# A change to a kernel

A Trainium2 kernel in raw Bass. Each change is traced through the code before it is run; then its result is given, and at the end why.

## The kernel

This version passes the check below. Parts that the changes do not touch are left out, as marked.

~~~python
from contextlib import ExitStack
import numpy as np
import concourse.bass as bass
from concourse import mybir
F32 = mybir.dt.float32
F16 = mybir.dt.float16
I32 = mybir.dt.int32
ALU = mybir.AluOpType
ACT = mybir.ActivationFunctionType
AX_X = mybir.AxisListType.X
NB, NT, NG = 4, 8, 4
T = NB * NT
N = NB * NT * NG
AHI, BHI, ALO, BLO = range(4)
WMA, WMB, WQA, WQB, WIN = 0, 1024, 1536, 2048, 2304
FSLOTS, RING, AHEAD = 4, 16, 2
LEAD, XSLOTS = 3, 5
# ... lines 18 to 28 left out
ORDER = tile_order()
LAST_OF = [max(t for t in range(T) if ORDER[t][0] == b) for b in range(NB)]
def where(n):
    return (*ORDER[n // NG], n % NG)
# ... lines 33 to 35 left out
def sections(n):
    both = n + 2 * AHEAD < N
# ... lines 38 to 43 left out
def turned_places():
    at, over = [], []
# ... lines 46 to 54 left out
def turned_at(m, n, lo, hi):
    return m.FTL[:, lo:hi] if n == N - 1 else m.FT[:, FT_AT[n] * 1024 + lo:FT_AT[n] * 1024 + hi]
# ... lines 57 to 63 left out
GROUPS = turn_groups()
GROUP_OF = {u: z for z, us in enumerate(GROUPS) for u in us}
def parts_place(u):
    z = GROUP_OF[u]
# ... lines 68 to 81 stand in the diff
    return off, [(0, cut)] + ([(cut, w)] if w > cut else [])
def wide(i):
# ... lines 84 to 93 left out
    return n + AHEAD < N - 1 and early(n + AHEAD)
def key_slot(b, i):
# ... lines 96 to 104 stand in the diff
    def wait_ge(self, sem, value):
        if value > self.met.get(id(sem), 0):
            self.eng.wait_ge(sem, value)
            self.met[id(sem)] = value
class Memory:
    def __init__(self, ctx, nc):
        self.nc = nc
        start = at = (nc.sbuf_base + 31) // 32 * 32
        self.place = {}
        def own(name, shape, dt=F32):
            nonlocal at
            self.place[name] = at
            t = self.over(name, name, 0, shape, dt)
            n = 2 if dt == F16 else 4
            for k in shape[1:]:
# ... lines 120 to 131 stand in the diff
        self.wdl = own("wdl", [128, 4, 384], F16)
        self.wfh = own("wfh", [128, 4, 512], F16)
        self.wfl = own("wfl", [128, 4, 512], F16)
        self.X = own("X", [128, XSLOTS, 512])
# ... lines 136 to 141 left out
        self.CC = own("CC", [128, 2, 2, 256], F16)
        self.KR = own("KR", [128, 4, 64])
        self.nwk = own("nwk", [128, 64])
        self.P = own("P", [128, 4, 1024])
        self.F = own("F", [128, FSLOTS, 2048], F16)
# ... lines 147 to 158 stand in the diff
        self.fw = over("fw", "WO", 2048, [128, 4, 512])
        self.fr = over("fr", "WO", 4096, [128, 4, 512])
        self.tv = over("tv", "V", 1024, [128, NG, 256])
        self.ua = over("ua", "P", 0, [128, 2048])
# ... lines 163 to 172 left out
        self.rows = over("rows", "WO", 7168, [1, 448])
# ... lines 174 to 179 left out
        at = 0
# ... lines 181 to 196 left out
        self.sm = bit("sm", [128, 8])
# ... lines 198 to 208 left out
        self.sq = bit("sq", [128, 2])
        self.sqp = bit("sqp", [128, 2])
# ... lines 211 to 218 stand in the diff
        self.pW = [banks[0][:, 0:512], banks[0][:, 512:1024], banks[1][:, 0:512], banks[1][:, 512:1024]]
    def over(self, name, base, at, shape, dt=F32):
        return self.nc.alloc_sbuf_tensor_at(name, shape, dt, offset=self.place[base] + 4 * at)
class Sems:
    def __init__(self, ctx, nc):
        def sem(name):
            return ctx.enter_context(nc.semaphore(name))
        def sems(name, n):
            return [sem(f"{name}{i}") for i in range(n)]
        self.ld_ident, self.ld_norm, self.ld_down = sem("ld_ident"), sem("ld_norm"), sem("ld_down")
        self.ld_ffn, self.ld_rope = sem("ld_ffn"), sem("ld_rope")
# ... lines 230 to 236 stand in the diff
        self.norms, self.scale, self.sc, self.sco = sem("norms"), sem("scale"), sem("sc"), sem("sco")
        self.wdh, self.wdl = sem("wdh"), sem("wdl")
        self.tern = sem("tern")
        self.ft, self.wfh, self.wfl = sem("ft"), sem("wfh"), sem("wfl")
        self.st, self.bn, self.ln, self.rms = sem("st"), sem("bn"), sem("ln"), sem("rms")
        self.lnr, self.rmr, self.rs = sem("lnr"), sem("rmr"), sem("rs")
        self.xn, self.xh, self.xl, self.xg, self.xq = sem("xn"), sem("xh"), sem("xl"), sem("xg"), sem("xq")
        self.dm, self.fm, self.cr, self.od, self.ss = sem("dm"), sem("fm"), sem("cr"), sem("od"), sem("ss")
        self.ch, self.cl, self.k0, self.kr, self.kp, self.kh, self.kl = (
            sem("ch"), sem("cl"), sem("k0"), sem("kr"), sem("kp"), sem("kh"), sem("kl"))
        self.kvs, self.wt, self.we, self.wk, self.wm, self.wom = (
            sem("kvs"), sem("wt"), sem("we"), sem("wk"), sem("wm"), sem("wom"))
# ... lines 249 to 255 stand in the diff
        self.ft_in = sems("ft_in", FSLOTS)
        self.pv, self.yh, self.yl, self.c, self.acc = sem("pv"), sem("yh"), sem("yl"), sem("c"), sem("acc")
# ... lines 258 to 265 left out
def fold_ready(s, *user):
    k, x = FOLDS[max(FOLD_NO[user] - 4, 0)]
    if FOLD_NO[user] < 4:
        return s.const, 1
    return ((s.we, 2 * k + x + 1), (s.we, 2 * k + x + 1), (s.wk, k + 1), (s.wpl, 2 * k + x - 2), (s.wpl, 2 * k + x - 2))[x]
def output_bank(m, o):
# ... lines 272 to 292 stand in the diff
    def __init__(self, e, m, s):
        self.e, self.m, self.s = e, m, s
# ... lines 295 to 321 left out
class TensorQueries:
    def __init__(self, e, m, s):
        self.e, self.m, self.s = e, m, s
    def up_ready(self, n):
# ... lines 326 to 328 left out
        elif n:
            e.wait_ge(s.ql, n)
    def up_half(self, n, h):
        m, (t, g) = self.m, divmod(n, NG)
        self.up_ready(n)
        at = WMB + 128 * h
# ... lines 335 to 379 left out
def tensor_prologue(e, m, s, tiles, queries):
    ident = m.ident[:, :]
    def sums(lo, hi, bank=m.pO):
# ... lines 383 to 429 left out
    e.eng.matmul(m.pO[:, 64:128], m.ones[0:1, :], m.rows[:, 384:448], start=True, stop=True).then_inc(s.rows, 1)
# ... lines 431 to 469 left out
    e.wait_ge(s.ropeq, NG)
# ... lines 471 to 474 left out
def tensor_attention(e, m, s, tiles, queries):
    def outputs(o):
# ... lines 477 to 483 left out
        at = (h // 2) * 128
        e.eng.matmul(output_bank(m, o), m.tv[:, k, at:at + 128], m.wo[:, o, :], start=True, stop=True).then_inc(s.wom, 1)
    def score(n, h):
        b, i, g = where(n)
        u = 4 * n + h
        off, cuts = score_cuts(u)
# ... lines 490 to 497 stand in the diff
            e.wait_ge(s.wfl, 4)
        for lo, hi in cuts:
            o, keys = m.pS[u % 2][:, off + lo:off + hi], slice(base + lo, base + hi)
            e.eng.matmul(o, qh, m.K[:, AHI, keys], start=True, stop=False)
            e.eng.matmul(o, qh, m.K[:, ALO, keys], start=False, stop=False)
            e.eng.matmul(o, ql, m.K[:, AHI, keys], start=False, stop=False)
            e.eng.matmul(o, qp, m.K[:, BHI, keys], start=False, stop=False)
            op = e.eng.matmul(o, qp, m.K[:, BLO, keys], start=False, stop=True)
# ... lines 506 to 520 stand in the diff
                e.eng.matmul(o, qh, K[:, ALO, keys], start=False, stop=False)
                e.eng.matmul(o, ql, K[:, AHI, keys], start=False, stop=False)
                e.eng.matmul(o, qp, K[:, BHI, keys], start=False, stop=False)
                if not halved(n, p):
                    op = e.eng.matmul(o, qp, K[:, BLO, keys], start=False, stop=True)
# ... lines 526 to 533 stand in the diff
                    if hi == cuts[-1][1]:
                        op.then_inc(s.s, 1)
    downs = ffns = 0
# ... lines 537 to 543 stand in the diff
            e.wait_ge(s.cr, downs)
            e.wait_ge(s.od, ffns)
        else:
# ... lines 547 to 571 stand in the diff
            e.eng.matmul(o, vh, lo, start=False, stop=False)
            op = e.eng.matmul(o, vl, hi, start=False, stop=stop)
        return op
# ... lines 575 to 590 stand in the diff
        e.wait_ge(s.yl, n + 1 + (p if n == N - 1 else 0))
        if g == 0 and p == 0:
            e.wait_ge(s.wol, 16)
            if n:
                e.wait_ge(s.acc, n // NG)
# ... lines 596 to 598 left out
        for h in (2 * p, 2 * p + 1):
            yh, yl = m.YH[:, n % 2, h * 128:h * 128 + 128], m.YL[:, n % 2, h * 128:h * 128 + 128]
# ... lines 601 to 613 left out
    for n in range(N - 1):
# ... lines 615 to 619 left out
        for q in range(4):
# ... lines 621 to 645 left out
            if q == 1 and (g == 3 and t + LEAD < T or g == 0 and t + LEAD - 1 < T):
                e.wait_ge(s.yl, n)
# ... lines 648 to 664 left out
class ScalarTiles:
    def __init__(self, e, m, s):
        self.e, self.m, self.s = e, m, s
    def copy(self, dst, src, scale=1.0):
        return self.e.eng.activation(dst, src, ACT.Copy, scale=scale)
    def root(self, dst, src, eps, done, t):
        e, m = self.e, self.m
        e.eng.activation(dst, src, ACT.Ln, bias=m.eps[:, eps:eps + 1]).then_inc(done, 1)
        e.wait_ge(done, 2 * t + 1)
        e.eng.activation(dst, dst, ACT.Exp, scale=-0.5).then_inc(done, 1)
    def ln_root(self, t):
        e, m, s = self.e, self.m, self.s
        e.wait_ge(s.bn, t + 1)
        e.wait_ge(s.const, 4)
# ... lines 679 to 686 left out
    def norm(self, t):
        e, m, s = self.e, self.m, self.s
        e.wait_ge(s.ln, t + 1)
        if t:
            e.wait_ge(s.xl, t)
# ... lines 692 to 694 left out
    def x_hi(self, t):
# ... lines 696 to 699 left out
        self.copy(m.XS[:, 0, :], m.XN[:, :]).then_inc(s.xh, 1)
    def down_out(self, t, bank):
# ... lines 702 to 705 left out
        self.copy(m.CR[:, :], bank[:, 0:384], m.IV[:, 0:1]).then_inc(s.cr, 1)
# ... lines 707 to 711 left out
        for j, (lo, hi) in enumerate(((0, 192), (192, 320), (320, 384))):
# ... lines 713 to 716 left out
    def parts_hi(self, t):
        e, m, s = self.e, self.m, self.s
        e.wait_ge(s.rms, t + 1)
# ... lines 720 to 726 stand in the diff
    def __init__(self, e, m, s):
        self.e, self.m, self.s = e, m, s
# ... lines 729 to 741 stand in the diff
    def square(src, col, done, p=128, scale=1.0, junk=m.JK):
# ... lines 743 to 751 left out
        e.eng.activation(dst, src, ACT.Square, scale=scale, accum_out=m.SQ[0:p, col:col + 1]).then_inc(done[0], 1)
        squared = done
    def turned(k):
        for x in range(2):
            e.wait_ge(s.wt, 3 * k + x + 1)
            if k >= 2:
                e.wait_ge(s.wm, 2 * k - 3 + x)
            copy(m.tq[k % 2][x][:, :], fold_bank(m, k, x)).then_inc(s.we, 1)
    def products_out(k):
# ... lines 761 to 764 left out
        copy(W[:, WMA:WMA + 512], fold_bank(m, k, 3), m.sq[:, 0:1]).then_inc(s.wph, 1)
        e.wait_ge(s.wm, 2 * k + 2)
        copy(W[64:128, WMB:WMB + 512], fold_bank(m, k, 4)[64:128, :], m.sq[64:128, 1:2]).then_inc(s.wph, 1)
        if k:
            e.wait_ge(s.wpl, 2 * k)
        copy(m.tmp[0:64, :], fold_bank(m, k, 4)[0:64, :], m.sq[0:64, 1:2]).then_inc(s.wph, 1)
    def rotary_out():
        e.wait_ge(s.ld_pb, 32)
        e.wait_ge(s.sc, 1)
        copy(m.WM[:, :, WQA:WQA + 256], m.pa[:, :, :], m.sqp[:, 0:1]).then_inc(s.wrh, 1)
        copy(m.WM[64:128, :, WQB:WQB + 256], m.pbw[64:128, :, :], m.sqp[64:128, 1:2]).then_inc(s.wrh, 1)
        copy(m.tmq[0:64, :, :], m.pbw[0:64, :, :], m.sqp[0:64, 1:2]).then_inc(s.wrh, 1)
# ... lines 777 to 782 left out
    def load_row(lo, hi, src):
        e.eng.dma_start(m.rows[:, lo:hi], src.rearrange("(a n) -> a n", a=1)).then_inc(s.ld_norm, 16)
# ... lines 785 to 789 left out
    e.eng.dma_start(m.ident[:, :], A["ident"]).then_inc(s.ld_ident, 16)
    tiles.ln_root(0)
    e.eng.dma_start(m.ua[:, :], A["Wq_up"][0:128, :]).then_inc(s.ld_ua, 16)
    e.eng.dma_start(m.ub[0:64, :], A["Wq_up"][128:192, :]).then_inc(s.ld_ub, 16)
# ... lines 794 to 798 left out
    copy(m.wdh[:, :, :], m.wd[:, :, :], m.AL[:, 0:1]).then_inc(s.wdh, 1)
# ... lines 800 to 834 left out
    for c in range(4):
        e.wait_ge(s.ft, c + 1)
        copy(m.wfh[:, c, :], fold_bank(m, "f", c), m.fsc[:, :]).then_inc(s.wfh, 1)
# ... lines 838 to 847 left out
def scalar_attention(e, m, s, A, out, tiles, queries):
    def copy(dst, src, scale=1.0):
        return e.eng.activation(dst, src, ACT.Copy, scale=scale)
    def exponent(u):
        w = columns(u)
        e.wait_ge(s.mk, u + 1)
        e.eng.activation(m.P[:, u % 4, 0:w], m.P[:, u % 4, 0:w], ACT.Exp, bias=m.nm[:, u % 8:u % 8 + 1], scale=-1.0,
                         accum_out=m.sm[:, u % 8:u % 8 + 1]).then_inc(s.ex, 1)
    def scaled_hi(u):
        w = columns(u)
        slot, z, at = parts_place(u)
        e.wait_ge(s.rc, u + 1)
        if z >= FSLOTS:
            e.wait_ge(s.ft_in[slot], 16 * (z // FSLOTS))
        copy(m.F[:, slot, at:at + w], m.P[:, u % 4, 0:w], m.rc[:, u % 8:u % 8 + 1]).then_inc(s.fh, 1)
    def values_hi(n):
# ... lines 864 to 874 stand in the diff
        e.eng.dma_start(m.X[:, t % XSLOTS, :], rows(A["x"], t)).then_inc(
            s.ld_x[t % XSLOTS], 16)
    def store_out(t):
        e.wait_ge(s.acc, t + 1)
        if t:
            e.wait_ge(s.st_o, 16 * t)
        e.eng.dma_start(rows(out, t), m.X[:, t % XSLOTS, :]).then_inc(s.st_o, 16)
    def store_half(k):
        e.wait_ge(s.acc, T + k)
# ... lines 884 to 890 stand in the diff
        e.wait_ge(s.wom, o + 1)
        copy(m.WO[:, k, 0, 512 * h:512 * h + 512], output_bank(m, o), m.AL[:, 4:5]).then_inc(s.woh, 1)
    e.wait_ge(s.wrl, 2)
    e.wait_ge(s.kvs, 1)
    e.wait_ge(s.wt, 3 * NG)
# ... lines 896 to 944 left out
    e.wait_ge(s.st_o, 16 * (T + 1))
class VectorTiles:
# ... lines 947 to 958 left out
        self.link(e.eng.scalar_tensor_tensor(out=v[3], in0=v[2], scalar=-0.5, in1=v[2], op0=ALU.mult, op1=ALU.mult))
# ... lines 960 to 962 left out
        e.eng.scalar_tensor_tensor(out=v[4], in0=v[0], scalar=1.5, in1=v[2], op0=ALU.add, op1=ALU.mult).then_inc(done, 1)
    def stats(self, t):
        e, m, s = self.e, self.m, self.s
        e.wait_ge(s.ld_x[t % XSLOTS], 16 * (t // XSLOTS + 1))
# ... lines 967 to 978 left out
        e.eng.scalar_tensor_tensor(out=m.NM[:, :], in0=m.MV[:, 0:1], scalar=-1.0, in1=m.SM[:, 4:5],
                                   op0=ALU.mult, op1=ALU.mult).then_inc(s.ln, 1)
    def x_signs(self, t):
# ... lines 982 to 989 left out
        e.eng.scalar_tensor_tensor(out=m.XS[:, 2, :], in0=m.XN[:, :], scalar=-0.33, in1=m.XG[:, :],
                                   op0=ALU.is_lt, op1=ALU.subtract).then_inc(s.xq, 1)
# ... lines 992 to 998 left out
    def parts_lo(self, t):
# ... lines 1000 to 1003 left out
        if t:
# ... lines 1005 to 1011 stand in the diff
        e.eng.scalar_tensor_tensor(out=m.CC[:, 0, 1, 0:192], in0=m.CR[:, 0:192], scalar=r[0],
                                   in1=m.CC[:, 0, 0, 0:192], op0=ALU.mult, op1=ALU.subtract)
        e.eng.scalar_tensor_tensor(out=m.CC[:, 1, 1, 0:128], in0=m.CR[:, 192:320], scalar=r[1],
                                   in1=m.CC[:, 1, 0, 0:128], op0=ALU.mult, op1=ALU.subtract).then_inc(s.cl, 1)
    def ffn_out(self, t, bank):
# ... lines 1017 to 1019 left out
        X = m.X[:, t % XSLOTS, :]
        e.eng.scalar_tensor_tensor(out=X, in0=bank, scalar=m.IV[:, 2:3], in1=X,
                                   op0=ALU.mult, op1=ALU.add).then_inc(s.od, 1)
class VectorQueries:
    def __init__(self, e, m, s):
        self.e, self.m, self.s = e, m, s
    def rotate(self, n):
# ... lines 1027 to 1032 left out
        if n:
            e.wait_ge(s.pl, n)
        e.eng.tensor_tensor(m.R1[:, :, :], src, tab(0, 0, 64), ALU.mult)
        e.eng.tensor_tensor(m.R2[:, :, 0:32], src[:, :, 32:64], tab(1, 0, 32), ALU.mult)
        e.eng.tensor_tensor(m.R2[:, :, 32:64], src[:, :, 0:32], tab(1, 32, 64), ALU.mult).then_inc(s.ropeq, 1)
# ... lines 1038 to 1045 stand in the diff
        link(e.eng.tensor_tensor(m.B[:, dst], src, m.goal[:, dst], ALU.mult))
        settle()
# ... lines 1048 to 1052 left out
    def half(dst, src):
# ... lines 1054 to 1064 left out
    def lower(out, src, scale, hi, done):
        e.eng.scalar_tensor_tensor(out=out, in0=src, scalar=scale, in1=hi, op0=ALU.mult,
                                   op1=ALU.subtract).then_inc(done, 1)
    def feed_forward(x):
        e.wait_ge(s.ld_ffn, 32)
        if x == 1:
            e.wait_ge(s.tern, 1)
            e.eng.scalar_tensor_tensor(out=m.fw[:, :, :], in0=m.fw[:, :, :], scalar=0.2, in1=m.tern[:, :, :],
                                       op0=ALU.is_gt, op1=ALU.subtract).then_inc(s.tern, 1)
# ... lines 1074 to 1081 left out
        link(e.eng.scalar_tensor_tensor(out=junk, in0=src, scalar=m.wq[0:64, 1:2], in1=src, op0=ALU.mult, op1=ALU.mult,
                                        accum_out=m.SQ[0:64, col:col + 1]))
# ... lines 1084 to 1086 left out
    def turned(k):
        e.wait_ge(s.wt, 3 * k + 3)
# ... lines 1089 to 1100 left out
    e.wait_ge(s.rows, 1)
# ... lines 1102 to 1104 left out
    e.wait_ge(s.const, 1)
    e.eng.scalar_tensor_tensor(out=m.rows[:, 0:64], in0=m.rows[:, 384:448], scalar=1.0, in1=m.rows[:, 384:448],
                               op0=ALU.mult, op1=ALU.mult, accum_out=m.SQ[0:1, 1:2]).then_inc(s.kp_sq, 1)
# ... lines 1108 to 1116 left out
    e.eng.scalar_tensor_tensor(out=m.wdl[:, :, :], in0=m.wd[:, :, :], scalar=m.AL[:, 0:1], in1=m.wdh[:, :, :],
                               op0=ALU.mult, op1=ALU.subtract).then_inc(s.wdl, 1)
# ... lines 1119 to 1138 left out
    link(e.eng.scalar_tensor_tensor(out=m.G[:, 12:13], in0=m.B[:, 7:8], scalar=2.5 / 14, in1=m.B[:, 6:7],
                                    op0=ALU.mult, op1=ALU.add))
# ... lines 1141 to 1155 left out
    e.wait_ge(s.wrh, 1)
    lower(m.WM[:, :, WQA + 256:WQA + 512], m.pa[:, :, :], m.sqp[:, 0:1], m.WM[:, :, WQA:WQA + 256], s.wrl)
    e.wait_ge(s.wrh, 3)
# ... lines 1159 to 1177 left out
    for c in range(4):
        e.wait_ge(s.wfh, c + 1)
        e.eng.scalar_tensor_tensor(out=m.wfl[:, c, :], in0=fold_bank(m, "f", c), scalar=m.fsc[:, :], in1=m.wfh[:, c, :],
                                   op0=ALU.mult, op1=ALU.subtract).then_inc(s.wfl, 1)
# ... lines 1182 to 1192 left out
    settle()
    powers(slice(4, 5), m.G[:, 14:15])
# ... lines 1195 to 1210 stand in the diff
        e.wait_ge(s.sm, u + 1)
        if u >= 8:
            e.wait_ge(s.fl, u - 7)
        e.eng.reciprocal(m.rc[:, u % 8:u % 8 + 1], m.sn[:, u % 8:u % 8 + 1]).then_inc(s.rc, 1)
    def scaled_lo(u):
        w, lo = columns(u), blocks_wide(u)
        slot, _, at = parts_place(u)
        e.wait_ge(s.fh, u + 1)
        e.eng.scalar_tensor_tensor(out=m.F[:, slot, at + lo:at + lo + w], in0=m.P[:, u % 4, 0:w],
                                   scalar=m.rc[:, u % 8:u % 8 + 1], in1=m.F[:, slot, at:at + w],
# ... lines 1221 to 1233 stand in the diff
        e.wait_ge(s.od, t + 1)
        e.eng.scalar_tensor_tensor(out=X, in0=m.pO, scalar=m.invo[:, :], in1=X,
                                   op0=ALU.mult, op1=ALU.add).then_inc(s.acc, 1)
    def accumulate_half(k):
        X = m.X[:, (T - 1) % XSLOTS, 256 * k:256 * k + 256]
        e.wait_ge(s.c, N)
        e.wait_ge(s.od, T)
        e.eng.scalar_tensor_tensor(out=X, in0=m.pO[:, 256 * k:256 * k + 256], scalar=m.invo[:, :], in1=X,
                                   op0=ALU.mult, op1=ALU.add).then_inc(s.acc, 1)
    def outputs_lo(o):
        k, h = divmod(o, 4)
        W = m.WO[:, k, :, 512 * h:512 * h + 512]
        e.wait_ge(s.woh, o + 1)
# ... lines 1247 to 1254 stand in the diff
    for u in range(4 * AHEAD):
        maximum(u)
# ... lines 1257 to 1265 left out
        if u == 3:
            tiles.stats(3)
# ... lines 1268 to 1273 stand in the diff
        first = broad or g <= 1
        for p in range(2):
# ... lines 1276 to 1313 left out
            if t + LEAD - 1 < T and (g, p) == (0, 0 if t else 1):
# ... lines 1315 to 1320 stand in the diff
                tiles.ln(t + LEAD)
            if t + LEAD < T and (g, p) == (2, 0):
# ... lines 1323 to 1327 left out
class PoolTiles:
    def __init__(self, e, m, s):
        self.e, self.m, self.s = e, m, s
    def x_lo(self, t):
        e, m, s = self.e, self.m, self.s
        e.wait_ge(s.xh, t + 1)
        e.eng.tensor_tensor(m.XS[:, 1, :], m.XN[:, :], m.XS[:, 0, :], ALU.subtract).then_inc(s.xl, 1)
# ... lines 1335 to 1341 stand in the diff
        e.eng.tensor_tensor(k2[:, 0:32], k0[:, 32:64], m.rope[:, i, 1, 0:32], ALU.mult)
        e.eng.tensor_tensor(k2[:, 32:64], k0[:, 0:32], m.rope[:, i, 1, 32:64], ALU.mult).then_inc(s.kr, 1)
        e.wait_ge(s.kr, t + 1)
        e.eng.tensor_tensor(k3, k1, k2, ALU.add).then_inc(s.kp, 1)
    def keys(self, t):
        e, m, s = self.e, self.m, self.s
        twice = m.KR[:, 3, :].unsqueeze(1).to_broadcast([128, 2, 64])
        hi, lo = (m.CC[:, 1, a, 128:256].rearrange("p (a n) -> p a n", a=2) for a in range(2))
        e.wait_ge(s.kp, t + 1)
        e.wait_ge(s.cl, t + 1)
        e.eng.tensor_copy(hi, twice).then_inc(s.kh, 1)
# ... lines 1353 to 1369 stand in the diff
    def rotated(self, n):
        e, m, s = self.e, self.m, self.s
        e.wait_ge(s.ropeq, n + 1)
        e.eng.tensor_tensor(m.R1[:, :, :], m.R1[:, :, :], m.R2[:, :, :], ALU.add).then_inc(s.ropea, 1)
# ... lines 1374 to 1381 stand in the diff
    for k, v in enumerate((LN_EPS, RMS_EPS)):
        e.eng.memset(m.eps[:, k:k + 1], v).then_inc(s.const, 1)
    e.eng.memset(m.goal[:, 0:8], 2.0 ** 15).then_inc(s.const, 1)
    e.wait_ge(s.const, 5)
    e.eng.memset(m.goal[:, 1:2], 16.0).then_inc(s.const, 1)
    e.eng.memset(m.goal[:, 3:4], 2.0 ** 15 / 14).then_inc(s.const, 1)
    e.eng.memset(m.bits[:, :].bitcast(I32), EXPONENT).then_inc(s.const, 1)
# ... lines 1389 to 1396 stand in the diff
    e.eng.dma_start(m.pbw[0:64, :, :], pe_v[128:192, :, :]).then_inc(s.ld_pb, 16)
# ... lines 1398 to 1400 left out
    outputs.load(1)
# ... lines 1402 to 1423 stand in the diff
        if u >= 8:
# ... lines 1425 to 1443 stand in the diff
                    tiles.rotate_keys(t + LEAD - 1)
                elif (g, p) == (1, 1):
# ... lines 1446 to 1453 stand in the diff
    def turn_x(self, t):
        e, m, s = self.e, self.m, self.s
        e.wait_ge(s.xh, t + 1)
        e.wait_ge(s.xl, t + 1)
# ... lines 1458 to 1467 left out
    def keep(self, t):
        e, m, s = self.e, self.m, self.s
        b, i = ORDER[t]
        at = key_slot(b, i)
        e.wait_ge(s.ch, t + 1)
        e.wait_ge(s.cl, t + 1)
# ... lines 1474 to 1490 stand in the diff
        self.dram = A["Wo"].rearrange("(h v) n -> v h n", v=128)
    def load(self, c):
        e, m, s = self.e, self.m, self.s
        e.eng.dma_start(m.wo[:, 4 * c:4 * c + 4, :], self.dram[:, 4 * c:4 * c + 4, :]).then_inc(s.ld_wo[c], 16)
def sync_prologue(e, m, s, A, tiles, outputs):
    def load_x(t):
        e.eng.dma_start(m.X[:, t, :], rows(A["x"], t)).then_inc(s.ld_x[t], 16)
    load_x(0)
    for lo, n, w in ((0, 192, "Wq_down"), (192, 128, "Wkv_down"), (320, 64, "Wk_pe")):
# ... lines 1500 to 1509 stand in the diff
    load_x(3)
    tiles.keep(0)
    tiles.turn_x(1)
def sync_attention(e, m, s, tiles, outputs):
    def turn_queries(n):
# ... lines 1515 to 1522 stand in the diff
            return
        n, h = divmod(GROUPS[z][0], 4)
        w = 128 * (where(n)[1] + 1)
# ... lines 1526 to 1531 stand in the diff
            e.wait_ge(s.pv, JBASE[FT_OVER[n] + 1])
        e.eng.dma_start_transpose(out=turned_at(m, n, at, at + end).rearrange("p (c q) -> p c q", q=128),
                                  in_=m.F[:, slot, 0:end]).then_inc(s.ft_in[slot], 16)
# ... lines 1535 to 1539 left out
    e.wait_ge(s.wom, 16)
# ... lines 1541 to 1600 left out
def constants():
# ... lines 1602 to 1604 left out
    rope = np.stack([np.concatenate([cos, cos], 1), np.concatenate([-sin, sin], 1)], 1).astype(np.float32)
    k = np.arange(128)
    mask = np.where(k[None, :] > k[:, None], np.float32(-3.0e38), np.float32(0)).astype(np.float32)
# ... lines 1608 to 1623 left out
~~~

## The check

Each version is built for the chip and then run in the instruction-level simulator with its race detector on. The run must end, and the outputs must be finite and agree with the reference within bounds. A version can fail by a data race, a semaphore race, a deadlock, NaN or inf, wrong values, a read of memory that it has not written, or a refusal by the build. The simulator fills memory that was never written with NaN and refuses most reads of bytes that still belong to an earlier tile.

## Change 1, to the kernel above

~~~diff
--- before.py
+++ after.py
@@ -68,14 +68,18 @@
     return z % FSLOTS, z, (u - GROUPS[z][0]) * 256 * (where(u // 4)[1] + 1)
 def whole(n):
     return n < 2 * NG or n + 2 * AHEAD >= N
-def side(u):
-    return u % 4 // 2
+def row_block(u):
+    return 2 * (u % 2) + u % 4 // 2
 def blocks_wide(u):
     return 128 * (where(u // 4)[1] + 1)
 def columns(u):
-    return blocks_wide(u) - (64 if side(u) == 0 and not whole(u // 4) else 0)
-def mask_end(u):
-    return 1088 if side(u) == 0 and whole(u // 4) else 1024
+    return blocks_wide(u) - 96 + 32 * row_block(u)
+def gap_end(u):
+    if whole(u // 4):
+        return blocks_wide(u)
+    return columns(u) + (32 if row_block(u) % 2 == 0 else 0)
+def gaps_before(u):
+    return sum(gap_end(v) > columns(v) for v in range(u))
 def score_cuts(u):
     off, w = (128 if where(u // 4)[1] == 4 else 0), columns(u)
     cut = min(512 - off, w)
@@ -96,9 +100,7 @@
     return b % 2 * NT + i
 def rows(dram, t):
     b, i = ORDER[t]
-    return by_places(dram[b, i * 128:i * 128 + 128, :])
-def by_places(dram):
-    return dram.rearrange("(a k) n -> k a n", a=2)
+    return dram[b, i * 128:i * 128 + 128, :]
 class Engine:
     def __init__(self, eng):
         self.eng, self.met = eng, {}
@@ -120,12 +122,11 @@
                 n *= k
             at += n
             return t
-        self.mask = own("mask", [128, 1088])
+        self.mask = own("mask", [128, 1024])
         self.rope = own("rope", [128, NT, 2, 64])
         self.WM = own("WM", [128, NG, WIN], F16)
         self.WO = own("WO", [128, NG, 2, 2048], F16)
         self.K = own("K", [128, 4, 2048], F16)
-        self.KT = own("KT", [128, 4, 128], F16)
         self.V = own("V", [128, 2 * NT, 2, 128], F16)
         self.C = own("C", [128, 2, 4, 128], F16)
         self.wdh = own("wdh", [128, 4, 384], F16)
@@ -147,12 +148,13 @@
         self.FT = own("FT", [128, RING * 1024], F16)
         self.Q = own("Q", [128, 4, 8, 128], F16)
         self.QP = own("QP", [128, 2, 4, 128], F16)
+        self.QT = own("QT", [128, 2, 4, 128], F16)
         self.QS = own("QS", [128, 2, 512], F16)
         self.R1 = own("R1", [128, 4, 64])
         self.R2 = own("R2", [128, 4, 64])
         self.YH = own("YH", [128, 2, 512], F16)
         self.YL = own("YL", [128, 2, 512], F16)
-        self.small = own("small", [128, 512])
+        self.small = own("small", [128, 288])
         over = self.over
         self.wd = over("wd", "WM", 1152, [128, 4, 384])
         self.tern = over("tern", "WO", 0, [128, 4, 512], F16)
@@ -211,8 +213,8 @@
         self.fsc = bit("fsc", [128, 1])
         self.neg = bit("neg", [128, 1])
         self.invo = bit("invo", [128, 1])
-        assert at <= 512
-        ctx.enter_context(nc.sbuf_tensor("map", [128, (self.place["small"] + 2048 - start) // 4], F32))
+        assert at <= 288
+        ctx.enter_context(nc.sbuf_tensor("map", [128, (self.place["small"] + 1152 - start) // 4], F32))
         banks = [ctx.enter_context(nc.psum_tensor(f"bank{i}", [128, 1024], F32)) for i in range(4)]
         self.pS, self.pY = banks[0:2], [banks[2][:, 0:512], banks[2][:, 512:1024]]
         self.pU, self.pO = banks[3][:, 0:512], banks[3][:, 512:1024]
@@ -230,7 +232,7 @@
         self.ld_ua, self.ld_pa, self.ld_kv, self.ld_wo = sem("ld_ua"), sem("ld_pa"), sem("ld_kv"), sems("ld_wo", 4)
         self.ld_ub, self.ld_pb, self.rows, self.zero = sem("ld_ub"), sem("ld_pb"), sem("rows"), sem("zero")
         self.ld_x, self.st_o, self.xt_in = sems("ld_x", XSLOTS), sem("st_o"), sem("xt_in")
-        self.c_in, self.k_in, self.v_in, self.k_at = sem("c_in"), sem("k_in"), sem("v_in"), sem("k_at")
+        self.c_in, self.k_in, self.v_in, self.gap = sem("c_in"), sem("k_in"), sem("v_in"), sem("gap")
         self.const, self.wqs, self.nwq = sem("const"), sem("wqs"), sem("nwq")
         self.wd_sq, self.f_sq, self.q_sq, self.b_sq, self.o_sq, self.kp_sq = (
             sem("wd_sq"), sem("f_sq"), sem("q_sq"), sem("b_sq"), sem("o_sq"), sem("kp_sq"))
@@ -249,7 +251,7 @@
         self.wph, self.wpl, self.wrh, self.wrl, self.woh, self.wol = (
             sem("wph"), sem("wpl"), sem("wrh"), sem("wrl"), sem("woh"), sem("wol"))
         self.upe, self.up, self.ropeq, self.ropea = sem("upe"), sem("up"), sem("ropeq"), sem("ropea")
-        self.qh, self.ql, self.ph, self.pl = sem("qh"), sem("ql"), sem("ph"), sem("pl")
+        self.qh, self.ql, self.ph, self.pl, self.qp = sem("qh"), sem("ql"), sem("ph"), sem("pl"), sem("qp")
         self.q_in = sems("q_in", 2)
         self.s, self.mk, self.ex, self.sm, self.rc, self.fh, self.fl = (
             sem("s"), sem("mk"), sem("ex"), sem("sm"), sem("rc"), sem("fh"), sem("fl"))
@@ -272,21 +274,18 @@
     return (m.pW[1], m.pW[3], m.pY[0], m.pY[1])[o % 4]
 def rotated_bank(m, n):
     return (m.pO if n < NG else m.pU)[:, 0:256]
-def rotated_parts(m, n):
-    flat = m.QS[:, n % 2, :]
-    hi = bass.AP(flat.tensor, flat.offset, [flat.ap[0], [320, 2], [128, 2], [1, 64]])
-    lo = bass.AP(flat.tensor, flat.offset + 64, [flat.ap[0], [192, 2], [128, 2], [1, 64]])
-    return hi, lo
+def rotated_parts(m, n, a):
+    parts = m.QS[64 * a:64 * a + 64, n % 2, :].rearrange("p (h x d) -> p x h d", x=2, d=64)
+    return parts[:, a, :, :], parts[:, 1 - a, :, :]
 def query_weights(m, n, h):
-    a, g = divmod(h, 2)
-    Q, heads = m.Q[:, n % 4, :, :], slice(2 * g, 2 * g + 2)
-    return [x[:, heads, :].rearrange("p h q -> p (h q)")[:, a::2] for x in (Q[:, 0:4, :], Q[:, 4:8, :], m.QP[:, n % 2, :, :])]
-def by_sides(turned):
-    return turned.rearrange("p (a g) (h q) -> p a g h q", a=2, h=2)
-def natural(values):
-    return values.rearrange("p (h a k) -> p h a k", a=2, k=64)
-def placed(values):
-    return values.rearrange("p (h k a) -> p h a k", a=2, k=64)
+    r = row_block(h)
+    return m.Q[:, n % 4, r, :], m.Q[:, n % 4, 4 + r, :], m.QP[:, n % 2, r, :]
+def by_blocks(turned):
+    return turned.rearrange("p (b a c q) -> p a b c q", a=2, b=2, q=128)
+def by_heads(values):
+    return values.rearrange("p (r h k) -> p h r k", r=4, k=32)
+def by_rows(values):
+    return values.rearrange("p (h r k) -> p h r k", r=4, k=32)
 def turned_x(s, t):
     return s.xt_in, 16 * (t + 2)
 class TensorTiles:
@@ -490,8 +489,8 @@
         base = key_slot(b, 0) * 128
         qh, ql, qp = query_weights(m, n, h)
         e.wait_ge(s.ql, n + 1)
-        e.wait_ge(s.q_in[n % 2], 16 * (n // 2 + 1))
-        e.wait_ge(s.k_at, n // NG + 1)
+        e.wait_ge(s.qp, n + 1)
+        e.wait_ge(s.k_in, 16 * (n // NG + 1))
         if u >= 2:
             e.wait_ge(s.mk, u - 1)
         else:
@@ -506,15 +505,15 @@
         op.then_inc(s.s, 1)
     def pair(n, p):
         b, i, g = where(n)
-        off, cuts = score_cuts(4 * n + 2 * p)
         base, K = key_slot(b, 0) * 128, m.K
         e.wait_ge(s.ql, n + 1)
-        e.wait_ge(s.q_in[n % 2], 16 * (n // 2 + 1))
-        e.wait_ge(s.k_at, n // NG + 1)
+        e.wait_ge(s.qp, n + 1)
+        e.wait_ge(s.k_in, 16 * (n // NG + 1))
         for h in (2 * p, 2 * p + 1):
             u = 4 * n + h
             qh, ql, qp = query_weights(m, n, h)
             e.wait_ge(s.mk, u - 1)
+            off, cuts = score_cuts(u)
             for lo, hi in cuts:
                 o, keys = m.pS[u % 2][:, off + lo:off + hi], slice(base + lo, base + hi)
                 e.eng.matmul(o, qh, K[:, AHI, keys], start=True, stop=False)
@@ -526,8 +525,10 @@
             if not halved(n, p):
                 op.then_inc(s.s, 1)
         if halved(n, p):
-            for lo, hi in cuts:
+            for c in range(len(cuts)):
                 for h, top in ((2 * p, 0), (2 * p + 1, 64)):
+                    off, cuts = score_cuts(4 * n + h)
+                    lo, hi = cuts[c]
                     o, keys = m.pS[h % 2][:, off + lo:off + hi], slice(base + lo, base + hi)
                     qp = query_weights(m, n, h)[2]
                     op = e.eng.matmul(o, qp[top:top + 64], K[top:top + 64, BLO, keys], start=False, stop=True)
@@ -537,7 +538,7 @@
     def weigh_ready(n):
         for z in range(GROUP_OF[4 * n], GROUP_OF[4 * n + 3] + 1):
             e.wait_ge(s.ft_in[z % FSLOTS], 16 * (z // FSLOTS + 1))
-        e.wait_ge(s.v_in, 32 * (n // NG + 1))
+        e.wait_ge(s.v_in, 16 * (n // NG + 1))
         if n >= 2:
             e.wait_ge(s.yl, n - 1)
         if n:
@@ -547,25 +548,25 @@
             e.wait_ge(s.wol, 16)
     def weighed(n, j, lo, hi):
         b, i, g = where(n)
-        ft = turned_at(m, n, 0, 1024 * (i + 1)).rearrange("p (h c q) -> p h c q", h=4, q=128)
+        ft = by_blocks(turned_at(m, n, 0, 1024 * (i + 1)))[:, lo:hi]
         V = m.V[:, key_slot(b, j), :, :]
-        o = m.pY[n % 2].rearrange("p (h a q) -> p a h q", h=4, a=2)[:, lo // 2:hi // 2]
-        return o, V[:, 0, :], V[:, 1, :], by_sides(ft[:, lo:hi, j, :]), by_sides(ft[:, lo:hi, i + 1 + j, :])
+        o = m.pY[n % 2].rearrange("p (a b q) -> p a b q", a=2, b=2)[:, lo:hi]
+        return o, V[:, 0, :], V[:, 1, :], ft[:, :, :, j, :], ft[:, :, :, i + 1 + j, :]
     def weigh(n, j, start=False, stop=False):
-        o, vh, vl, hi, lo = weighed(n, j, 0, 4)
+        o, vh, vl, hi, lo = weighed(n, j, 0, 2)
         if start:
             weigh_ready(n)
         e.eng.matmul(o, vh, hi, start=start, stop=False)
         e.eng.matmul(o, vh, lo, start=False, stop=False)
         e.eng.matmul(o, vl, hi, start=False, stop=stop).then_inc(s.pv, 1)
     def diagonal_half(n, x, start=False):
-        o, vh, vl, hi, lo = weighed(n, where(n)[1], 0, 2)
+        o, vh, vl, hi, lo = weighed(n, where(n)[1], 0, 1)
         if start:
             weigh_ready(n)
         v, f = ((vh, hi), (vh, lo), (vl, hi))[x]
         e.eng.matmul(o, v[0:64], f[0:64], start=start, stop=False)
     def diagonal_rest(n, first, stop=False):
-        o, vh, vl, hi, lo = weighed(n, where(n)[1], 2, 4)
+        o, vh, vl, hi, lo = weighed(n, where(n)[1], 1, 2)
         if first:
             op = e.eng.matmul(o, vh, hi, start=False, stop=stop)
         else:
@@ -575,16 +576,16 @@
     def weigh_pair(p):
         n = N - 1
         b, i, g = where(n)
-        for z in (GROUP_OF[4 * n + p], GROUP_OF[4 * n + p + 2]):
+        for z in range(GROUP_OF[4 * n], GROUP_OF[4 * n + 3] + 1):
             e.wait_ge(s.ft_in[z % FSLOTS], 16 * (z // FSLOTS + 1))
         e.wait_ge(s.yl, n - 1 + p)
-        ft = turned_at(m, n, 0, 1024 * (i + 1)).rearrange("p (h c q) -> p h c q", h=4, q=128)[:, p::2, :, :]
-        o = m.pY[(n + p) % 2][:, 0:256].rearrange("p (h a q) -> p a h q", h=2, a=2)
+        ft = by_blocks(turned_at(m, n, 0, 1024 * (i + 1)))[:, :, :, :, 64 * p:64 * p + 64]
+        o = m.pY[(n + p) % 2][:, 0:256].rearrange("p (a b q) -> p a b q", a=2, b=2)
         for j in range(i + 1):
             V = m.V[:, key_slot(b, j), :, :]
-            e.eng.matmul(o, V[:, 0, :], ft[:, :, j, :], start=(j == 0), stop=False)
-            e.eng.matmul(o, V[:, 0, :], ft[:, :, i + 1 + j, :], start=False, stop=False)
-            op = e.eng.matmul(o, V[:, 1, :], ft[:, :, j, :], start=False, stop=(j == i))
+            e.eng.matmul(o, V[:, 0, :], ft[:, :, :, j, :], start=(j == 0), stop=False)
+            e.eng.matmul(o, V[:, 0, :], ft[:, :, :, i + 1 + j, :], start=False, stop=False)
+            op = e.eng.matmul(o, V[:, 1, :], ft[:, :, :, j, :], start=False, stop=(j == i))
         op.then_inc(s.pv, 1)
     def combine(n, p):
         b, i, g = where(n)
@@ -720,7 +721,7 @@
         if t:
             e.wait_ge(s.c_in, 16 * t)
             e.wait_ge(s.k_in, 16 * t)
-            e.wait_ge(s.v_in, 32 * t)
+            e.wait_ge(s.v_in, 16 * t)
         self.copy(m.CC[:, 0, 0, 0:192], m.CR[:, 0:192], m.RM[:, 4, 0:1])
         self.copy(m.CC[:, 1, 0, 0:128], m.CR[:, 192:320], m.RM[:, 4, 1:2]).then_inc(s.ch, 1)
 class ScalarQueries:
@@ -729,13 +730,16 @@
     def queries_hi(self, n):
         e, m, s = self.e, self.m, self.s
         e.wait_ge(s.up, n + 1)
-        e.eng.activation(m.Q[:, n % 4, 0:4, :].rearrange("p h q -> p (h q)"), m.pU, ACT.Copy).then_inc(s.qh, 1)
+        hi = by_heads(m.Q[:, n % 4, 0:4, :].rearrange("p r q -> p (r q)"))
+        e.eng.activation(hi, by_rows(m.pU), ACT.Copy).then_inc(s.qh, 1)
     def rotated_hi(self, n):
         e, m, s = self.e, self.m, self.s
         e.wait_ge(s.ropea, n + 1)
         if n >= 2:
             e.wait_ge(s.q_in[n % 2], 16 * (n // 2))
-        e.eng.activation(rotated_parts(m, n)[0], m.R1.rearrange("p (g h) d -> p g h d", g=2), ACT.Copy).then_inc(s.ph, 1)
+        for a in range(2):
+            op = e.eng.activation(rotated_parts(m, n, a)[0], m.R1[64 * a:64 * a + 64, :, :], ACT.Copy)
+        op.then_inc(s.ph, 1)
 def scalar_prologue(e, m, s, A, tiles, queries):
     copy = tiles.copy
     squared = 0
@@ -864,11 +868,11 @@
         e.wait_ge(s.pv, JBASE[n + 1])
         if n >= 2:
             e.wait_ge(s.c, n - 1)
-        copy(placed(m.YH[:, n % 2, :]), natural(m.pY[n % 2])).then_inc(s.yh, 1)
+        copy(by_rows(m.YH[:, n % 2, :]), by_heads(m.pY[n % 2])).then_inc(s.yh, 1)
     def last_values_hi(p):
         e.wait_ge(s.pv, JBASE[N - 1] + 1 + p)
         e.wait_ge(s.c, N - 2)
-        copy(placed(m.YH[:, (N - 1) % 2, 256 * p:256 * p + 256]), natural(m.pY[(N - 1 + p) % 2][:, 0:256])).then_inc(s.yh, 1)
+        copy(by_rows(m.YH[:, (N - 1) % 2, 256 * p:256 * p + 256]), by_heads(m.pY[(N - 1 + p) % 2][:, 0:256])).then_inc(s.yh, 1)
     def load_x(t):
         if t >= XSLOTS:
             e.wait_ge(s.st_o, 16 * (t - XSLOTS + 1))
@@ -884,7 +888,7 @@
         if k == 0:
             e.wait_ge(s.st_o, 16 * (T - 1))
         at = slice(256 * k, 256 * k + 256)
-        e.eng.dma_start(rows(out, T - 1)[:, :, at], m.X[:, (T - 1) % XSLOTS, at]).then_inc(s.st_o, 16)
+        e.eng.dma_start(rows(out, T - 1)[:, at], m.X[:, (T - 1) % XSLOTS, at]).then_inc(s.st_o, 16)
     def outputs_out(o):
         k, h = divmod(o, 4)
         e.wait_ge(s.sco, 1)
@@ -1005,7 +1009,7 @@
             e.wait_ge(s.kl, t)
             e.wait_ge(s.c_in, 16 * t)
             e.wait_ge(s.k_in, 16 * t)
-            e.wait_ge(s.v_in, 32 * t)
+            e.wait_ge(s.v_in, 16 * t)
         e.eng.scalar_tensor_tensor(out=m.KR[:, 0, :], in0=m.CR[:, 320:384], scalar=r[2], in1=m.nwk[:, :],
                                    op0=ALU.mult, op1=ALU.mult).then_inc(s.k0, 1)
         e.wait_ge(s.ch, t + 1)
@@ -1038,8 +1042,15 @@
     def queries_lo(self, n):
         e, m, s = self.e, self.m, self.s
         e.wait_ge(s.qh, n + 1)
-        hi, lo = (m.Q[:, n % 4, 4 * x:4 * x + 4, :].rearrange("p h q -> p (h q)") for x in range(2))
-        e.eng.tensor_tensor(lo, m.pU, hi, ALU.subtract).then_inc(s.ql, 1)
+        hi, lo = (by_heads(m.Q[:, n % 4, 4 * x:4 * x + 4, :].rearrange("p r q -> p (r q)")) for x in range(2))
+        e.eng.tensor_tensor(lo, by_rows(m.pU), hi, ALU.subtract).then_inc(s.ql, 1)
+    def rotated_rows(self, n):
+        e, m, s = self.e, self.m, self.s
+        e.wait_ge(s.q_in[n % 2], 16 * (n // 2 + 1))
+        if n >= 2:
+            e.wait_ge(s.s, 4 * (n - 1))
+        e.eng.tensor_copy(m.QP[:, n % 2, :, :].rearrange("p r (h k) -> p r h k", k=32),
+                          m.QT[:, n % 2, :, :].rearrange("p h (r k) -> p r h k", k=32)).then_inc(s.qp, 1)
 def vector_prologue(e, m, s, tiles, queries):
     link, settle = tiles.link, tiles.settle
     def powers(dst, src):
@@ -1195,16 +1206,18 @@
     e.eng.tensor_scalar(m.invo[:, :], m.IV[:, 4:5], 2.0 ** -12, None, ALU.mult).then_inc(s.sco, 1)
     tiles.ffn_out(1, m.pY[0])
     queries.queries_lo(3)
+    queries.rotated_rows(0)
+    queries.rotated_rows(1)
 def vector_attention(e, m, s, tiles, queries):
     def maximum(u):
-        w, end = columns(u), mask_end(u)
+        w = columns(u)
         off, _ = score_cuts(u)
         e.wait_ge(s.s, u + 1)
         if u >= 4:
             e.wait_ge(s.fl, u - 3)
         if u >= 8:
             e.wait_ge(s.ex, u - 7)
-        e.eng.tensor_tensor_reduce(out=m.P[:, u % 4, 0:w], in0=m.pS[u % 2][:, off:off + w], in1=m.mask[:, end - w:end],
+        e.eng.tensor_tensor_reduce(out=m.P[:, u % 4, 0:w], in0=m.pS[u % 2][:, off:off + w], in1=m.mask[:, 1024 - w:1024],
                                    scale=m.neg[:, :], scalar=3.0e38, op0=ALU.add, op1=ALU.min,
                                    accum_out=m.nm[:, u % 8:u % 8 + 1]).then_inc(s.mk, 1)
     def inverse(u):
@@ -1221,13 +1234,13 @@
                                    op0=ALU.mult, op1=ALU.subtract).then_inc(s.fl, 1)
     def values_lo(n):
         e.wait_ge(s.yh, n + 1)
-        e.eng.tensor_tensor(placed(m.YL[:, n % 2, :]), natural(m.pY[n % 2]), placed(m.YH[:, n % 2, :]),
+        e.eng.tensor_tensor(by_rows(m.YL[:, n % 2, :]), by_heads(m.pY[n % 2]), by_rows(m.YH[:, n % 2, :]),
                             ALU.subtract).then_inc(s.yl, 1)
     def last_values_lo(p):
         e.wait_ge(s.yh, N + p)
         half = slice(256 * p, 256 * p + 256)
-        e.eng.tensor_tensor(placed(m.YL[:, (N - 1) % 2, half]), natural(m.pY[(N - 1 + p) % 2][:, 0:256]),
-                            placed(m.YH[:, (N - 1) % 2, half]), ALU.subtract).then_inc(s.yl, 1)
+        e.eng.tensor_tensor(by_rows(m.YL[:, (N - 1) % 2, half]), by_heads(m.pY[(N - 1 + p) % 2][:, 0:256]),
+                            by_rows(m.YH[:, (N - 1) % 2, half]), ALU.subtract).then_inc(s.yl, 1)
     def accumulate(t):
         X = m.X[:, t % XSLOTS, :]
         e.wait_ge(s.c, NG * (t + 1))
@@ -1247,8 +1260,8 @@
         e.eng.scalar_tensor_tensor(out=W[:, 1, :], in0=output_bank(m, o), scalar=m.AL[:, 4:5], in1=W[:, 0, :],
                                    op0=ALU.mult, op1=ALU.subtract).then_inc(s.wol, 1)
     e.wait_ge(s.sco, 1)
-    e.wait_ge(s.ld_rope, 64)
-    e.wait_ge(s.const, 10)
+    e.wait_ge(s.ld_rope, 80)
+    e.wait_ge(s.const, 9)
     e.wait_ge(s.zero, 1)
     e.wait_ge(s.wt, 3 * NG)
     e.wait_ge(s.o_sq, 4)
@@ -1268,6 +1281,7 @@
     inverse(4 * AHEAD - 1)
     outputs_lo(14)
     outputs_lo(15)
+    queries.rotated_rows(2)
     for n in range(N):
         t, g = divmod(n, NG)
         broad = n + AHEAD < N and wide(where(n + AHEAD)[1])
@@ -1315,6 +1329,8 @@
                 tiles.rms(t + LEAD - 1)
             if t + LEAD - 1 < T and (g, p) == ((0, 1) if t else (1, 0)):
                 tiles.parts_lo(t + LEAD - 1)
+            if p and n + AHEAD + 1 < N:
+                queries.rotated_rows(n + AHEAD + 1)
             if t + LEAD + 1 < T and (g, p) == (3, 1):
                 tiles.stats(t + LEAD + 1)
             if t + LEAD < T and (g, p) == (1, 0):
@@ -1335,7 +1351,7 @@
     def rotate_keys(self, t):
         e, m, s = self.e, self.m, self.s
         i = ORDER[t][1]
-        e.wait_ge(s.ld_rope, 64)
+        e.wait_ge(s.ld_rope, 80)
         e.wait_ge(s.k0, t + 1)
         k0, k1, k2, k3 = (m.KR[:, j, :] for j in range(4))
         e.eng.tensor_tensor(k1, k0, m.rope[:, i, 0, :], ALU.mult)
@@ -1353,17 +1369,6 @@
         e.eng.tensor_copy(m.CC[:, 0, :, 192:256], m.CC[:, 0, :, 128:192])
         e.wait_ge(s.kh, t + 1)
         e.eng.tensor_tensor(lo, twice, hi, ALU.subtract).then_inc(s.kl, 1)
-    def keep_keys(self, t):
-        e, m, s = self.e, self.m, self.s
-        b, i = ORDER[t]
-        at = key_slot(b, i) * 128
-        e.wait_ge(s.k_in, 16 * (t + 1))
-        if b:
-            e.wait_ge(s.wom, 16)
-        if b >= 2:
-            e.wait_ge(s.s, 4 * NG * (LAST_OF[b - 2] + 1))
-        e.eng.tensor_copy(m.K[:, :, at:at + 128].rearrange("p c (a k) -> p c a k", a=2),
-                          m.KT.rearrange("p c (k a) -> p c a k", a=2)).then_inc(s.k_at, 1)
 class PoolQueries:
     def __init__(self, e, m, s):
         self.e, self.m, self.s = e, m, s
@@ -1374,8 +1379,11 @@
     def rotated_lo(self, n):
         e, m, s = self.e, self.m, self.s
         e.wait_ge(s.ph, n + 1)
-        hi, lo = rotated_parts(m, n)
-        e.eng.tensor_tensor(lo, m.R1.rearrange("p (g h) d -> p g h d", g=2), hi, ALU.subtract).then_inc(s.pl, 1)
+        for a in range(2):
+            hi, lo = rotated_parts(m, n, a)
+            op = e.eng.tensor_tensor(lo, m.R1[64 * a:64 * a + 64, :, :], hi, ALU.subtract)
+        op.then_inc(s.pl, 1)
+        e.wait_ge(s.pl, n + 1)
 def gpsimd_prologue(e, m, s, A, tiles, queries, outputs):
     e.eng.memset(m.SQ[:, :], 0.0).then_inc(s.const, 1)
     e.eng.memset(m.ones[:, :], 1.0).then_inc(s.const, 1)
@@ -1389,8 +1397,7 @@
     e.wait_ge(s.ld_x[0], 16)
     e.eng.dma_start(m.kv[:, :, :], A["Wkv_up"].rearrange("p (a n) -> p a n", a=2)).then_inc(s.ld_kv, 16)
     tiles.x_lo(0)
-    e.eng.memset(m.mask[:, 256:960], 0.0).then_inc(s.const, 1)
-    e.eng.memset(m.mask[:, 1024:1088], -3.0e38).then_inc(s.const, 1)
+    e.eng.memset(m.mask[:, 256:992], 0.0).then_inc(s.const, 1)
     e.wait_ge(s.ld_ua, 16)
     pe_v = A["Wq_pe"].rearrange("p (g n) -> p g n", g=4)
     e.eng.dma_start(m.pa[:, :, :], pe_v[0:128, :, :]).then_inc(s.ld_pa, 16)
@@ -1402,22 +1409,22 @@
     tiles.rotate_keys(0)
     tiles.keys(0)
     e.eng.tensor_scalar(m.tern[:, :, :], m.fw[:, :, :], -0.2, None, ALU.is_lt).then_inc(s.tern, 1)
-    tiles.keep_keys(0)
-    e.wait_ge(s.v_in, 32)
+    e.wait_ge(s.v_in, 16)
     outputs.load(2)
     outputs.load(3)
     tiles.x_lo(1)
+    e.wait_ge(s.xl, 2)
     for n in range(3):
         queries.rotated(n)
         queries.rotated_lo(n)
     tiles.rotate_keys(1)
     tiles.keys(1)
+    e.wait_ge(s.kl, 2)
     queries.rotated(3)
     queries.rotated_lo(3)
     tiles.x_lo(2)
     e.wait_ge(s.fm, 1)
     e.eng.memset(m.mask[:, 0:256], 0.0).then_inc(s.zero, 1)
-    tiles.keep_keys(1)
 def gpsimd_attention(e, m, s, tiles, queries):
     def scale_sum(u):
         e.wait_ge(s.ex, u + 1)
@@ -1425,19 +1432,36 @@
             e.wait_ge(s.rc, u - 7)
         e.eng.tensor_scalar(m.sn[:, u % 8:u % 8 + 1], m.sm[:, u % 8:u % 8 + 1], 2.0 ** -12, None,
                             ALU.mult).then_inc(s.sm, 1)
+    def zero_gap(u):
+        slot, z, at = parts_place(u)
+        w, lo, end = columns(u), blocks_wide(u), gap_end(u)
+        if end == w:
+            return
+        if z >= FSLOTS:
+            e.wait_ge(s.ft_in[slot], 16 * (z // FSLOTS))
+        both = m.F[:, slot, at:at + 2 * lo].rearrange("p (x c) -> p x c", x=2)
+        e.eng.memset(both[:, :, w:end], 0.0).then_inc(s.gap, 1)
+    e.wait_ge(s.wrh, 3)
+    e.wait_ge(s.wrl, 2)
+    e.wait_ge(s.wt, 3 * NG)
     for u in range(4 * AHEAD):
         scale_sum(u)
+        zero_gap(u)
     for n in range(N):
         t, g = divmod(n, NG)
         for p in range(2):
             u = 4 * (n + AHEAD) + 2 * p
             if u < 4 * N:
                 scale_sum(u)
+                zero_gap(u)
                 scale_sum(u + 1)
+                zero_gap(u + 1)
             if n + 2 * AHEAD < N:
                 if p == 0:
                     queries.rotated(n + 2 * AHEAD)
                 else:
+                    e.wait_ge(s.sm, u + 2)
+                    e.wait_ge(s.gap, gaps_before(u + 2))
                     queries.rotated_lo(n + 2 * AHEAD)
             if t + LEAD - 1 < T:
                 if (g, p) == (1, 0):
@@ -1446,8 +1470,6 @@
                     tiles.keys(t + LEAD - 1)
             if (g, p) == (1, 1) and t + LEAD < T:
                 tiles.x_lo(t + LEAD)
-            if (g, p) == (3, 1) and t + LEAD - 1 < T:
-                tiles.keep_keys(t + LEAD - 1)
 class SyncTiles:
     def __init__(self, e, m, s):
         self.e, self.m, self.s = e, m, s
@@ -1474,17 +1496,16 @@
         e.wait_ge(s.kl, t + 1)
         if t >= 2:
             e.wait_ge(s.up, NG * (t - 1))
-            e.wait_ge(s.k_at, t)
         if b:
             e.wait_ge(s.wom, 16)
         if b >= 2:
+            e.wait_ge(s.s, 4 * NG * (LAST_OF[b - 2] + 1))
             e.wait_ge(s.pv, JBASE[NG * (LAST_OF[b - 2] + 1)])
         e.eng.dma_start_transpose(out=m.C[:, t % 2, :, :], in_=m.CC[:, 0, :, :].rearrange("p a n -> p (a n)")).then_inc(
             s.c_in, 16)
-        e.eng.dma_start_transpose(out=m.KT[:, :, :],
+        e.eng.dma_start_transpose(out=m.K[:, :, at * 128:at * 128 + 128],
                                   in_=m.CC[:, 1, :, :].rearrange("p a n -> p (a n)")).then_inc(s.k_in, 16)
-        for a in range(2):
-            e.eng.dma_start(m.V[64 * a:64 * a + 64, at, :, :], m.CC[a::2, 1, :, 0:128]).then_inc(s.v_in, 16)
+        e.eng.dma_start(m.V[:, at, :, :], m.CC[:, 1, :, 0:128]).then_inc(s.v_in, 16)
 class Outputs:
     def __init__(self, e, m, s, A):
         self.e, self.m, self.s = e, m, s
@@ -1500,10 +1521,9 @@
         e.eng.dma_start(m.wd[:, :, lo:lo + n], A[w].rearrange("(c p) n -> p c n", p=128)).then_inc(s.ld_down, 16)
     tiles.turn_x(0)
     load_x(1)
-    for a in range(2):
-        e.eng.dma_start(m.rope[a::2, :, :, :], A["rope"].rearrange("(n a k) x d -> a k n x d", a=2, k=64)[a]).then_inc(s.ld_rope, 16)
-    e.eng.dma_start(m.mask[0:64, 960:1024], A["mask"][0:64, 0:64]).then_inc(s.ld_rope, 16)
-    e.eng.dma_start(m.mask[64:128, 960:1024], A["mask"][0:64, 0:64]).then_inc(s.ld_rope, 16)
+    e.eng.dma_start(m.rope[:, :, :, :], A["rope"].rearrange("(n p) x d -> p n x d", p=128)).then_inc(s.ld_rope, 16)
+    for h in range(4):
+        e.eng.dma_start(m.mask[32 * h:32 * h + 32, 992:1024], A["mask"][0:32, 0:32]).then_inc(s.ld_rope, 16)
     e.eng.dma_start(m.fw[:, :, :], A["weight"].rearrange("(c p) n -> p c n", p=128)).then_inc(s.ld_ffn, 16)
     e.eng.dma_start(m.fr[:, :, :], A["rram"].rearrange("(c p) n -> p c n", p=128)).then_inc(s.ld_ffn, 16)
     load_x(2)
@@ -1515,8 +1535,8 @@
         e.wait_ge(s.ph, n + 1)
         e.wait_ge(s.pl, n + 1)
         if n >= 2:
-            e.wait_ge(s.s, 4 * (n - 1))
-        e.eng.dma_start_transpose(out=m.QP[:, n % 2, :, :], in_=m.QS[:, n % 2, :]).then_inc(s.q_in[n % 2], 16)
+            e.wait_ge(s.qp, n - 1)
+        e.eng.dma_start_transpose(out=m.QT[:, n % 2, :, :], in_=m.QS[:, n % 2, :]).then_inc(s.q_in[n % 2], 16)
     def turn_probabilities(u):
         slot, z, end = parts_place(u)
         if u != GROUPS[z][-1]:
@@ -1526,6 +1546,8 @@
         at, end = h * 2 * w, end + 2 * w
         e.wait_ge(s.fh, u + 1)
         e.wait_ge(s.fl, u + 1)
+        if gaps_before(u + 1):
+            e.wait_ge(s.gap, gaps_before(u + 1))
         if n == N - 1:
             e.wait_ge(s.up, N)
         elif FT_OVER[n] is not None:
~~~

### Trace

1. The hunks in order.
- Helpers: `side`/`mask_end` become `row_block`, `gap_end`, `gaps_before`; `columns` changes.
- `rows` is natural order.
- Memory: `mask` 1088 to 1024, `KT` removed, `QT` added, `small` 512 to 288.
- Semaphores: `k_at` out, `gap` and `qp` in.
- Views: `rotated_parts`, `query_weights`, `by_blocks`, `by_heads`, `by_rows`.
- Tensor: score and pair waits, cuts per head, weigh views, `v_in` 16 per tile.
- Scalar: permuted `queries_hi`, split `rotated_hi`, permuted values.
- Vector: `queries_lo`, new `rotated_rows`, mask slice, `ld_rope` 80, `const` 9.
- Pool: `keep_keys` removed, `rotated_lo` split, `zero_gap` added, several waits.
- Sync: K transposed directly, one V DMA, rope and mask loads, `QT` target, `gap` wait.

2. Row blocks. `row_block(u)` gives h=0,1,2,3 the blocks 0,2,1,3. A score tile holds 4 heads by 32 rows of block r, so the last key needed is 32r+31 of the diagonal block, and `blocks_wide(u) - 96 + 32 * row_block(u)` gives 32, 96, 64, 128 for i=0. The mask is one 32x32 triangle loaded at `32 * h` in columns 992:1024; `1024 - w:1024` ends on it. Columns 0:256 come from `zero`, 256:992 from the memset, 992:1024 from DMA. All are waited on before `maximum`. This closes.

3. Counts. `ld_rope` is 16 for rope plus 4*16 for the mask, 80. `const`: SQ, ones, two eps and goal make 5; goal 1, goal 3 and bits make 8; the mask makes 9. `v_in`: one DMA per tile, 16, and all four printed waits are rescaled. The printed part of vector `rotate` shows no rope wait. If it relies on the up-projection, that needs `C` from `keep(0)`, which waits `e.wait_ge(s.kl, t + 1)`, and Pool reaches `kl` only after `ld_rope` 80. The lines of `rotate` left out cannot be checked.

4. Query layout. `queries_hi` writes `by_heads` (r h k) from `by_rows` (h r k), both [128,4,4,32]. `queries_lo` matches, with one PSUM input and one SBUF input, which the Trainium skill's PSUM page allows (at most one tensor input from PSUM). `rotated_rows` copies `QT` (h, r k) to `QP` (r, h k), both viewed as p r h k. The stationary slices are contiguous 128 columns.

5. Does the halved BLO product still take the high part? `rotated_parts` puts hi at x=0 for rows 0:64 and x=1 for rows 64:128. Head index 2p has r=0 or 1 (rows below 64) and uses top 0; 2p+1 has r=2 or 3 and uses top 64. They agree. The split instructions have all operands on the same partition half. The `ph` and `pl` increments sit on the second instruction of a FIFO engine, and for Pool each core finishes its share of the first before the second, so completion of the second covers both.

6. Cuts in `pair`. For i=4, off=128: cut 384, widths 544 to 640, two cuts for every head. For i=3, at most 512, one cut. For i=7, widths 928 to 1024, two. `range(len(cuts))` is therefore right for both heads, and `hi == cuts[-1][1]` tests the current head's cuts.

7. Weighing views. FT holds (h c q) with h=2b+a; `by_blocks` yields a, b; output (a b q) is index 2a+b, which is r. a=0 is r=0,1, the half that `diagonal_half` contracts over 64 keys. `weigh_pair` takes q 64p:64p+64, two heads of 32 rows; `by_heads` on 256 columns infers h=2, written to `YH` at 256*p. `YH` ends as (h, row) in natural order, matching `rows(out, t)`.

8. Is every FT row that a matmul reads finite? Non-whole r=0 ends at bw-96 with gap to bw-64; r=1 ends at bw-64; r=2 gap to bw; r=3 full. So r=0,1 have 64 valid rows and r=2,3 have 128. Whole tiles are zeroed to bw. Both F halves are covered by `rearrange("p (x c) -> p x c", x=2)`. The columns left stale for r=0,1 now lie under h=0 and h=2 instead of h=0 and h=1. They are moved by the transpose but not multiplied. Whether each was written earlier depends on `tile_order` and `turn_groups`, left out; n<8 is whole and still fills every column of its parts.

9. `zero_gap` against other users of F. It waits `ft_in[slot]` at 16*(z//FSLOTS), the same condition as `scaled_hi`, and its columns are disjoint from the hi and lo writes. The sync transpose waits `gaps_before(u + 1)`, which counts u itself. The prologue's weights in F: Pool waits `wrh` 3, `wrl` 2, `wt` 12, but not `kvs`. Could a reader behind `kvs` race? `scale_sum(0)` precedes `zero_gap(0)` and waits `ex` 1, which ScalarE raises after its own `e.wait_ge(s.kvs, 1)`. Ordered.

10. Can Pool's new wait cycle? `zero_gap(u)` waits for a group whose last member is at most u-4. That needs `fl` of u-4, and `maximum(u)` waits `fl` u-3, so `scaled_lo(u-4)` precedes `maximum(u)` on VectorE. Of the sums, Pool blocks only those after u, needed later than that. An FT reuse wait asks for `pv` of an earlier n, which needs no later sum. No cycle shows.

11. `rotated_rows`. At n=0, p=1: n+3=3, waits `s.s` 8 (scores of 0 and 1, consumed in the opening loop) and `q_in[1]` 32. Middle, n=10: index 13, `s.s` 48, scores through n=11, whose maxima were issued in iteration 9. Last: n=28, index 31. QT reuse: `turn_queries` waits `qp` n-1, so the copy of n-2 is done. QP reuse: scores of n-2 done through `s.s`. `score` and `pair` wait `qp`.

12. Could `rotated_rows(0)` and `(1)` at the end of the vector prologue hang? They need `turn_queries(0)` and `(1)`, in lines left out near `e.wait_ge(s.wom, 16)`. `rotated_hi(2)` and `(3)` already wait on both transposes; Pool's prologue `rotated_lo(2)` and `(3)` wait on `ph` in turn. Since Vector `rotate(3)` waits `pl` 3, transpose 0 must come inside the prologue. Transpose 1 needs `ph` 2 and `pl` 2, also raised there. In the kernel before the change, `maximum(4)` needed `q_in[1]` before the `outputs_lo(14)` that follows the loop. The exact sync order stays unseen; no cycle follows from printed lines. `turn_queries` for the steady loop is likewise unseen; Pool supplies n+3 in iteration n-1, ahead of VectorE's use.

13. Direct K transpose. Output is [128,4,128] with a step of 2048 elements, and 256-byte multiples keep the 32-byte alignment. Destination SBUF, 2-byte dtype and HWDGE hold; the Trainium skill's DMA page measures a transpose with a non-contiguous middle dim, so the form runs. Reuse for b>=2 waits `s.s` and `pv`; scores wait `k_in`. `keep(0)` now writes K without Pool's place in line; overlays on K are in lines left out.

14. Space falls: 256 bytes of mask and 896 of `small` go, `KT` and `QT` are 1024 each. `assert at <= 288` depends on allocations left out.

15. No fault follows from the printed lines. The riskiest new access is the `zero_gap` memset into F, closed by its `ft_in` wait, by `ex` for the prologue bytes, and by the sync `gap` wait. The remaining doubt is in the hidden sync order, K overlays and the size of `small`. The forecast is a pass.

Verdict before the run: it passes the check (chance of passing: 73 in 100).

### Result

The version passed the check. It also gave the right result on a Trainium2 chip.

## Why change 1 passed

A near version failed with a data race:

~~~text
RaceCondition: Serialization hazard (Pool instruction with Q7 core 0 reading SBUF partitions 64-79 then Pool instruction with Q7 core 4 reading SBUF partitions 64-79): the earlier instruction is Pool instruction #41 and engine Pool is only synchronized with Pool instructions through #39 when the current instruction issues; two Q7 cores both reading, or both writing, the same 16 SBUF partitions at the same time can corrupt data and hang the Pool engine (seen on trn2 hardware). Make the Pool engine wait for the earlier instruction's completion before it issues the current one.
Earlier instruction:
[cut]
~~~

From that version to this one:

~~~diff
--- before.py
+++ after.py
@@ -1384,4 +1384,5 @@
             op = e.eng.tensor_tensor(lo, m.R1[64 * a:64 * a + 64, :, :], hi, ALU.subtract)
         op.then_inc(s.pl, 1)
+        e.wait_ge(s.pl, n + 1)
 def gpsimd_prologue(e, m, s, A, tiles, queries, outputs):
     e.eng.memset(m.SQ[:, :], 0.0).then_inc(s.const, 1)
@@ -1413,4 +1414,5 @@
     outputs.load(3)
     tiles.x_lo(1)
+    e.wait_ge(s.xl, 2)
     for n in range(3):
         queries.rotated(n)
@@ -1418,4 +1420,5 @@
     tiles.rotate_keys(1)
     tiles.keys(1)
+    e.wait_ge(s.kl, 2)
     queries.rotated(3)
     queries.rotated_lo(3)
@@ -1458,4 +1461,6 @@
                     queries.rotated(n + 2 * AHEAD)
                 else:
+                    e.wait_ge(s.sm, u + 2)
+                    e.wait_ge(s.gap, gaps_before(u + 2))
                     queries.rotated_lo(n + 2 * AHEAD)
             if t + LEAD - 1 < T:
~~~

The easiest place to break is the split `rotated_lo`. Its second instruction works on `m.R1[64 * a:64 * a + 64, :, :]` with a=1, so it starts at partition 64 and Q7 core 0 takes partitions 64-79. Any Pool compute instruction over all 128 partitions gives those partitions to core 4. The message states the rule: two cores both reading, or both writing, the same 16 partitions at once can corrupt data and hang the engine, so Pool must wait for completion.

The near version lacked `e.wait_ge(s.pl, n + 1)`. Its message has core 0 first and core 4 second, so the earlier instruction is a start-64 one, #41. The later instruction is cut off. It is likely `rotate_keys(1)` after `rotated_lo(2)`, because `rotated(n)` waits on `ropeq`, which `rotate` raises only after its own `pl` wait.

The other added waits face the reverse order, full width first. `e.wait_ge(s.sm, u + 2)` and `e.wait_ge(s.gap, gaps_before(u + 2))` finish the sums and gap memsets before the split pair, since `ph` says nothing about them. `xl` 2 and `kl` 2 stand ahead of the prologue's pairs; there `ph` follows a full-width `rotated` queued after that work, so by the printed lines these two look spare. What each of these alone prevents: not run.

The trace in hindsight. The forecast was right, but no step tested the deciding risk. Step 5 covers only the completion of the two halves; which core serves partitions 64-79 in neighbouring Pool instructions was never asked, and the added `pl`, `xl`, `kl`, `sm` and `gap` waits were not explained. Step 15 is false in "The riskiest new access is the `zero_gap` memset into F": it is the start-64 half of `rotated_lo`, held by those waits.

Step 14 is false in "`KT` and `QT` are 1024 each": `QT` is 2*4*128*2 = 2048 bytes. The net is still a fall, of 128 bytes.

Step 11 is false in "Last: n=28, index 31": `N` is 4*8*4 = 128, so the last call in the loop is at n=124, index 127. The waits have the same form there.

Steps 3, 8, 10, 12, 13 and 14 rested partly on left-out lines. The pass settles the doubts about sync order, K overlays and `small`.

To carry over. When a Pool compute instruction is split so that one half starts at partition 64, check that a completion wait separates it from each neighbouring full-width Pool instruction, before and after, because different Q7 cores then serve the same 16 partitions.
